# A change to a kernel

A Trainium2 kernel in raw Bass. Each change is traced through the code before it is run; then its result is given, and at the end why.

## The inputs

From the reference program:

~~~python
kernel_name = 'mk_adj_ffn_d1_adj_r2_488191'
_drawn_inputs = setup_inputs
def setup_inputs(seed: int=0):
    np.random.seed(seed)
    _w = jnp.asarray
    def _rec_inputs():
        import jax
        import jax.numpy as jnp
        _gk = jax.random.key(seed)
        x = -0.0005207 + 1.001 * jax.random.normal(jax.random.fold_in(_gk, 1), (8192, 128), jnp.float32)
        _a = jax.random.bernoulli(jax.random.fold_in(_gk, 2), 0.000488281, (8192, 8192))
        _a = jnp.logical_or(_a, jnp.eye(8192, dtype=bool))
        _af = _a.astype(jnp.float32)
        _af = _af / jnp.maximum(_af.sum(-1, keepdims=True), 1.0)
        adj = _af
        return (x, adj)
    x, adj = _rec_inputs()
    def _L0_gnn_setup():
        import jax, jax.numpy as jnp
        import numpy as np
        N = 4096
        IN_DIM = 128
        OUT_DIM = 128
        key = jax.random.key(seed)
        k1, k2, k3 = jax.random.split(key, 3)
        features = jax.random.normal(k1, (N, IN_DIM), dtype=jnp.float32)
        A = jax.random.uniform(k2, (N, N), dtype=jnp.float32)
        A = A / jnp.sum(A, axis=-1, keepdims=True)
        weight = jax.random.normal(k3, (IN_DIM * 2, OUT_DIM), dtype=jnp.float32) * np.sqrt(6.0 / (IN_DIM * 2 + OUT_DIM))
        bias = jnp.zeros((OUT_DIM,), dtype=jnp.float32)
        return {'features': features, 'A': A, 'weight': weight, 'bias': bias}
    _L0_gnn_all = _L0_gnn_setup()
    _L0_gnn_in = {k: v for k, v in _L0_gnn_all.items() if k in ('weight', 'bias')}
    del _L0_gnn_all
    def _L0_ffn_setup():
        import jax, jax.numpy as jnp
        import numpy as np
        C = 128
        HID = 512
        E = 8
        TEMP = 1.0
        key = jax.random.key(seed)
        ks = jax.random.split(key, 7)
        x = jax.random.normal(ks[0], (8, 8192, C), dtype=jnp.float32)
        W1 = jax.random.normal(ks[1], (C, HID), dtype=jnp.float32) * 0.02
        b1 = jnp.zeros((HID,), dtype=jnp.float32)
        Wg = jax.random.normal(ks[2], (HID, E), dtype=jnp.float32) * 0.02
        bg = jnp.zeros((E,), dtype=jnp.float32)
        Wd = jax.random.normal(ks[3], (E, HID, C), dtype=jnp.float32) * 0.02
        bd = jnp.zeros((E, C), dtype=jnp.float32)
        return {'x': x, 'W1': W1, 'b1': b1, 'Wg': Wg, 'bg': bg, 'Wd': Wd, 'bd': bd}
    _L0_ffn_all = _L0_ffn_setup()
    _L0_ffn_in = {k: v for k, v in _L0_ffn_all.items() if k in ('W1', 'b1', 'Wg', 'bg', 'Wd', 'bd')}
    del _L0_ffn_all
    return {'x': x, 'adj': adj, 'L0_gnn_weight': _L0_gnn_in['weight'], 'L0_gnn_bias': _L0_gnn_in['bias'], 'L0_ffn_W1': _L0_ffn_in['W1'], 'L0_ffn_b1': _L0_ffn_in['b1'], 'L0_ffn_Wg': _L0_ffn_in['Wg'], 'L0_ffn_bg': _L0_ffn_in['bg'], 'L0_ffn_Wd': _L0_ffn_in['Wd'], 'L0_ffn_bd': _L0_ffn_in['bd']}
def setup_inputs(seed=0):
    import zlib
    import numpy as np
    out = dict(_drawn_inputs(seed))
    spreads = {'L0_gnn_bias': (0.0, 0.1),
     'L0_ffn_b1': (0.0, 0.8),
     'L0_ffn_bg': (0.0, 0.628),
     'L0_ffn_bd': (0.0, 0.8)}
    factors = {'L0_ffn_W1': 7.651, 'L0_ffn_Wg': 7.237, 'L0_ffn_Wd': 8.0}
    for name, (base, spread) in spreads.items():
        noise = np.random.default_rng([zlib.crc32(name.encode()), seed]).standard_normal(out[name].shape)
        drawn = base * np.exp(spread * noise) if base else spread * noise
        out[name] = jnp.asarray(drawn.astype(out[name].dtype))
    for name, factor in factors.items():
        out[name] = (out[name] * factor).astype(out[name].dtype)
    return out
~~~

## The kernel

This version passes the check below. Parts that the changes do not touch are left out, as marked.

~~~python
from contextlib import ExitStack
import concourse.bass as bass
from concourse import mybir
F32 = mybir.dt.float32
F32R = mybir.dt.float32r
BF16 = mybir.dt.bfloat16
I32 = mybir.dt.int32
U32 = mybir.dt.uint32
ALU = mybir.AluOpType
ACT = mybir.ActivationFunctionType
AX_X = mybir.AxisListType.X
P = 128
N = 8192
D = 128
HID = 512
E = 8
BT = 4
BN = BT * P
NB = N // BN
KH = HID // P
G = 4
NC = N // P // G
RAW = 4
HC = 2
GH = G // HC
NH = NC * HC
HL = 4
XS = 4
REGION = N + P
ROW = D + 4
DUMMY = E * REGION
MAXT = N // P + E
assert MAXT % 24 == 0
PAIRS = MAXT // 2
EPS = 1e-5
PASS = 4
RING = 6
EARLY = (N - 2 * BN - E * (P - 1)) // P // 24 * 24
C_ID, C_TRI, C_ONE = 0, P, 2 * P
C_IOTA = 3 * P
C_BASE = C_IOTA + E
C_HALF = C_BASE + E + 1
C_E = C_HALF + BT
C_P = C_E + BT * E
C_J = C_P + 1
C_ROW0 = C_J + MAXT
C_UPTO = C_ROW0 + P
C_MEAN = C_UPTO + E * E
C_QUARTER = C_MEAN + BT
C_EPS = C_QUARTER + BT
C_LEN = C_EPS + BT
def kernel_body(nc, x, adj, w12, gnn_b, w1, b1, wg, bg, wd, bd, consts, tokens, out):
    with ExitStack() as ctx:
        def sb(name, shape, dt=F32, stack=ctx):
            return stack.enter_context(nc.sbuf_tensor(name, shape, dt))
        def sem(name):
            return ctx.enter_context(nc.semaphore(name))
        buckets = nc.dram_tensor("buckets", [DUMMY + P, ROW], F32, kind="Internal").ap()
        ps = ctx.enter_context(nc.psum_tensor("ps", [P, 8, 512], F32))
        AGG, TB, HB, GB, ZB = 0, 2, 3, 5, (6, 3)
# ... lines 61 to 80 left out
        zh = sb("zh", [P, N], F32R, one)
# ... lines 82 to 131 left out
        wd2 = sb("wd2", [P, KH * E, 2, D], F32R, two)
# ... lines 133 to 161 left out
        wd_in, bd_in, wdh_done, wdl_done = sem("wd_in"), sem("bd_in"), sem("wdh_done"), sem("wdl_done")
# ... lines 163 to 169 left out
        def ln_index(q):
            return q + NC
        def load_rows(eng, k, i, ts=range(2)):
            for t in ts:
                r = eng.value_load(tab[0:1, 0, bass.ds(i * 2 + t, 1)], min_val=0, max_val=DUMMY)
                eng.dma_start(rows2[:, k, t, :], buckets[bass.ds(r, P), :]).then_inc(rows_in[k], 16)
        def pad_regions(eng, experts):
            for e in experts:
                r = eng.value_load(padslot[0:1, e:e + 1], min_val=0, max_val=DUMMY)
                eng.dma_start(buckets[bass.ds(r, P), :], padrows[:]).then_inc(padded, 16)
# ... lines 180 to 182 left out
            def load_x(slot_, g):
                sp.dma_start(xg[:, slot_, :], x[bass.ds(g * P, P), :]).then_inc(xg_in[slot_], 16)
            def load_chunk(b, c):
                if not (isinstance(b, int) and b == 0 and c < RAW):
                    sp.wait_ge(lo_done, b * NH + (c - RAW + 1) * HC)
                sp.dma_start(raw[:, c % RAW, :, :].rearrange("p h n -> p (h n)"), adj[bass.ds((b * NC + c) * P, P), :]).then_inc(raw_in[c % RAW], 16)
# ... lines 189 to 203 left out
                    sp.wait_ge(xn_done, g - XS + 1)
                    load_x(g % XS, g)
            def block_loads(b, s):
                for c in range(NC):
                    load_chunk(b, c)
                    if c == 0:
                        if isinstance(b, int):
                            sp.wait_ge(xn_done, NC)
                            if b >= 3:
                                sp.wait_ge(x2_done, b - 2)
                        else:
                            sp.wait_ge(x2_done, b - 2)
                        load_x(s, b - 1)
            block_loads(1, 0)
            block_loads(2, 1)
            with sp.Fori(1, NB // 2 - 1) as i:
                block_loads(i * 2 + 1, 0)
                block_loads(i * 2 + 2, 1)
            block_loads(NB - 1, 0)
            sp.wait_ge(x2_done, NB - 2)
            load_x(1, NB - 1)
            sp.wait_ge(pad_done, 1)
            sp.dma_start(buckets[DUMMY:DUMMY + P, :], padrows[:]).then_inc(padded, 16)
            sp.wait_ge(lo_done, NB * NH - (RAW - 2) * HC)
            sp.dma_start(wdraw[:], wd).then_inc(wd_in, 16)
            sp.wait_ge(part_done, NB * NH)
            sp.dma_start(bdb[:], bd.partition_broadcast(P)).then_inc(bd_in, 16)
            sp.wait_ge(early_done, 1)
            sp.wait_ge(scattered, 16 * BT * (NB - 2))
            for k in range(RING):
                load_rows(sp, k, k)
            def later_rows(i, pads=False):
                for k in range(RING):
                    sp.wait_ge(o_done[k], i)
                    load_rows(sp, k, i * RING + k)
                    if pads:
                        pad_regions(sp, range(k * E // RING, (k + 1) * E // RING))
            sp.wait_ge(padslot_done, 1)
            later_rows(1, pads=True)
            with sp.Fori(2, EARLY // 2 // RING) as i:
                later_rows(i)
            sp.wait_ge(tab_done, 1)
            sp.wait_ge(scattered, 16 * BT * NB)
            sp.wait_ge(padded, 16 * (E + 1))
            with sp.Fori(EARLY // 2 // RING, PAIRS // RING) as i:
                later_rows(i)
        @block.scalar
        def _(act):
            def split_hi(b, c):
                act.wait_ge(raw_in[c % RAW], (b * (NC // RAW) + c // RAW + 1) * 16)
                for h in range(HC):
                    j = c * HC + h
                    if not (isinstance(b, int) and b == 0 and j < HL):
                        act.wait_ge(part_done, b * NH + (j - HL + 1))
                    act.copy(hi[:, j % HL, :], raw[:, c % RAW, h, :]).then_inc(hi_done, 1)
            def start_apply(g):
                act.wait_ge(nm_done, g + 1)
                if g >= 2:
                    act.wait_ge(xnt_done, g - 1)
                for t in range(BT):
                    last = act.activation(xn[:, g % 2, t, :], xg[:, g % XS, t * D:(t + 1) * D], ACT.Identity,
                                          bias=nm[:, g % 2, t:t + 1], scale=rs[:, g % 2, t:t + 1])
                last.then_inc(xn_done, 1)
            def turned_copy(g):
                act.wait_ge(xnt_done, g + 1)
                if g >= 1:
                    act.wait_ge(zu_done, g)
                act.copy(turned[:], ps[:, TB, :]).then_inc(turned_done, 1)
            def z_hi(g):
                act.wait_ge(zu_done, g + 1)
                act.copy(zh[:, g * BN:(g + 1) * BN].rearrange("p (t d) -> p t d", t=BT),
                         ps[:, ZB[g % 2]:ZB[g % 2] + 2, :].rearrange("p a (b d) -> p (a b) d", b=4)[:, 1::2, :]
                         ).then_inc(zh_done, 1)
            start_apply(0)
            act.dma_start(gbb[:], gnn_b.partition_broadcast(P)).then_inc(gb_in, 16)
            turned_copy(0)
            start_apply(1)
            start_apply(2)
            z_hi(0)
            turned_copy(1)
            split_hi(0, 0)
            start_apply(3)
            for c in range(NC):
                if c + 1 < NC:
                    z_hi(c + 1)
                if c + 2 < NC:
                    turned_copy(c + 2)
                if c + 1 < NC:
                    split_hi(0, c + 1)
                if c + 4 < NC:
                    start_apply(c + 4)
            act.wait_ge(w1_in, 16)
            act.copy(w1h[:], w1raw).then_inc(w1h_done, 1)
            act.wait_ge(w_in, 16 * 4)
            def aggregate_copy(q, s):
                act.wait_ge(part_done, q * NH + NH)
                act.copy(turned[:], ps[:, AGG + s, :]).then_inc(agt_done, 1)
            def ln_hi(q):
                act.wait_ge(xnt_done, ln_index(q) + 1)
                act.copy(xh[:], ps[:, TB, :]).then_inc(xh_done, 1)
            def block_norm(q, s):
                act.wait_ge(nm_done, ln_index(q) + 1)
                for t in range(BT):
                    last = act.activation(xn[:, 0, t, :], rows[:, s, t, 0:D], ACT.Identity,
                                          bias=nm[:, 0, t:t + 1], scale=rs[:, 0, t:t + 1])
                last.then_inc(xn_done, 1)
            def gelu(q, h):
                act.wait_ge(h_done, q * KH + (h + 1))
                act.activation(hid[:, h, :], ps[:, HB + h % 2, :], ACT.Gelu, bias=b1c[:, h:h + 1]).then_inc(gelu_done, 1)
            def behind(q, s, c):
                if c == 1:
                    aggregate_copy(q, s)
                if c == 7:
                    block_norm(q, s)
                if c == 10:
                    ln_hi(q)
                if c == 13:
                    gelu(q, 0)
                    gelu(q, 1)
                if c == 15:
                    gelu(q, 2)
                    gelu(q, 3)
            def body(b, s):
                for c in range(NC):
                    behind(b - 1, 1 - s, c)
                    split_hi(b, c)
            body(1, 1)
            with act.Fori(1, NB // 2) as i:
                body(i * 2, 0)
                body(i * 2 + 1, 1)
            def ln_hi2(i, s):
                act.wait_ge(t2_done, i + 1)
                act.copy(xh2[:, s, :], ps[:, T2B + s, 0:2 * P]).then_inc(xh2_done, 1)
            def hidden_hi(i, s):
                act.wait_ge(h2_done, i + 1)
                if not (isinstance(i, int) and i < 2):
                    act.wait_ge(hl_done, i * 2 - 2)
                for h in range(KH):
                    act.activation(hid2[:, s, h, :], ps[:, H2B + 2 * s + h // 2, (h % 2) * 2 * P:(h % 2 + 1) * 2 * P],
                                   ACT.Gelu, bias=b1c[:, h:h + 1]).then_inc(gelu2_done, 1)
                    if h == 2:
                        act.wait_ge(gelu2_done, i * KH + 2)
                        if not (isinstance(i, int) and i < 2):
                            act.wait_ge(y_done, i - 1)
                        act.copy(hh[:, s, 0:2, :], hid2[:, s, 0:2, :]).then_inc(hh_done, 1)
                act.wait_ge(gelu2_done, i * KH + KH)
                act.copy(hh[:, s, 2:4, :], hid2[:, s, 2:4, :]).then_inc(hh_done, 1)
            for c in range(NC):
                behind(NB - 1, (NB - 1) % 2, c)
                if c == 1:
                    act.wait_ge(wd_in, 16)
                    for k in range(KH):
                        ks = slice(k * E, (k + 1) * E)
                        act.copy(wd2[:, ks, 0, :], wdraw[:].rearrange("p (k d) -> p k d", d=D)[:, ks, :]).then_inc(wdh_done, 1)
                if c == 7:
                    act.wait_ge(bd_in, 16)
                    act.copy(bd2[:, :, 0, :], bdb[:].rearrange("p (e d) -> p e d", d=D)).then_inc(bdh_done, 1)
                    act.copy(pick0[:], cst[:, C_ROW0:C_ROW0 + P]).then_inc(pick_in, 1)
                if c == 13:
                    ln_hi2(0, 0)
            ln_hi2(1, 1)
            hidden_hi(0, 0)
            ln_hi2(2, 0)
            hidden_hi(1, 1)
            with act.Fori(1, PAIRS // 2 - 1) as i:
                ln_hi2(i * 2 + 1, 1)
                hidden_hi(i * 2, 0)
                ln_hi2(i * 2 + 2, 0)
                hidden_hi(i * 2 + 1, 1)
            ln_hi2(PAIRS - 1, 1)
            hidden_hi(PAIRS - 2, 0)
            hidden_hi(PAIRS - 1, 1)
        @block.vector
        def _(dve):
            def split_lo(b, c):
                for h in range(HC):
                    j = c * HC + h
                    dve.wait_ge(hi_done, b * NH + (j + 1))
                    nc.vector.tensor_tensor(lo[:, j % HL, :], raw[:, c % RAW, h, :], hi[:, j % HL, :].bitcast(F32),
                                            ALU.subtract).then_inc(lo_done, 1)
            def ln_stats(n, tile, v=0):
                for t in range(BT):
                    last = nc.vector.bn_stats(st[:, v, t, :], tile(t))
                last.then_inc(bn_done, 1)
            def ln_scalars(n, v=0):
                dve.wait_ge(rs_done, n + 1)
                nc.vector.scalar_tensor_tensor(out=nm[:, v, :], in0=ms[:, v, :], scalar=-0.5, in1=rs[:, v, :],
                                               op0=ALU.mult, op1=ALU.mult).then_inc(nm_done, 1)
            def x_tile(g):
                return lambda t: xg[:, g % XS, t * D:(t + 1) * D]
            def start_stats(g):
                dve.wait_ge(xg_in[g % XS], 16 * (g // XS + 1))
                ln_stats(g, x_tile(g), g % 2)
            def z_lo(g):
                dve.wait_ge(zh_done, g + 1)
                if g == 0:
                    dve.wait_ge(gb_in, 16)
                zu = ps[:, ZB[g % 2]:ZB[g % 2] + 2, :].rearrange("p a (b d) -> p (a b) d", b=4)
                nc.vector.tensor_tensor(u[:, g * BN:(g + 1) * BN].rearrange("p (t d) -> p t d", t=BT), zu[:, 0::2, :],
                                        gbb[:].unsqueeze(1).to_broadcast([P, BT, D]), ALU.add)
                sl = slice(g * BN, (g + 1) * BN)
                nc.vector.tensor_tensor(zl[:, sl].rearrange("p (t d) -> p t d", t=BT), zu[:, 1::2, :],
                                        zh[:, sl].bitcast(F32).rearrange("p (t d) -> p t d", t=BT),
                                        ALU.subtract).then_inc(zl_done, 1)
            start_stats(0)
            dve.wait_ge(cst_in, 16)
            nc.vector.tensor_copy(tri[:], cst[:, C_TRI:C_TRI + P])
            nc.vector.tensor_copy(ones[:], cst[:, C_ONE:C_ONE + P])
            nc.vector.tensor_copy(run[:], cst[:, C_BASE:C_BASE + E + 1])
            start_stats(1)
            ln_scalars(0, 0)
            start_stats(2)
            ln_scalars(1, 1)
            start_stats(3)
            ln_scalars(2, 0)
            z_lo(0)
            for c in range(NC):
                if c == 0:
                    ln_scalars(3, 1)
                split_lo(0, c)
                if c == 0:
                    start_stats(4)
                if c + 1 < NC:
                    z_lo(c + 1)
                if c + 4 < NC:
                    ln_scalars(c + 4, c % 2)
                if c + 5 < NC:
                    start_stats(c + 5)
            dve.wait_ge(w1h_done, 1)
            nc.vector.tensor_tensor(w1l[:], w1raw, w1h[:].bitcast(F32), ALU.subtract).then_inc(w1l_done, 1)
            def residual(q, s):
                dve.wait_ge(ag_turned, q + 1)
                nc.vector.tensor_tensor(pre[:], ps[:, TB, :], u[:, bass.ds(q * BN, BN)], ALU.add).then_inc(pre_done, 1)
                if isinstance(q, int):
                    dve.wait_ge(xg_in[s], 16 * (NC // XS + q // 2 + 1))
                dve.wait_ge(pre_done, q + 1)
                if not (isinstance(q, int) and q < 2):
                    dve.wait_ge(scattered, (q - 1) * (16 * BT))
                nc.vector.scalar_tensor_tensor(out=rows[:, s, :, 0:D], in0=pre[:].rearrange("p (t d) -> p t d", t=BT),
                                               scalar=0.0, in1=xg[:, s, :].rearrange("p (t d) -> p t d", t=BT),
                                               op0=ALU.max, op1=ALU.add).then_inc(x2_done, 1)
            def x2_tile(s):
                return lambda t: rows[:, s, t, 0:D]
            def ln_lo(q, s):
                dve.wait_ge(xh_done, q + 1)
                nc.vector.tensor_tensor(xl[:], ps[:, TB, :], xh[:].bitcast(F32), ALU.subtract).then_inc(xl_done, 1)
            def row_scalars(q, s):
                dve.wait_ge(nm_done, ln_index(q) + 1)
                nc.vector.tensor_copy(rows[:, s, :, D], rs[:, 0, :])
                nc.vector.tensor_copy(rows[:, s, :, D + 1], nm[:, 0, :])
            def behind(q, s, c, xcount):
                if c == 4:
                    dve.wait_ge(xg_in[s], xcount)
                    residual(q, s)
                if c == 5:
                    dve.wait_ge(x2_done, q + 1)
                    ln_stats(ln_index(q), x2_tile(s))
                if c == 6:
                    ln_scalars(ln_index(q))
                if c == 7:
                    row_scalars(q, s)
                if c == 11:
                    ln_lo(q, s)
            def route(r, s, c):
                four = ps[:, GB, 0:BT * E].rearrange("p (t e) -> p t e", t=BT)
                iota = cst[:, C_IOTA:C_IOTA + E].unsqueeze(1).to_broadcast([P, BT, E])
                if c == 7:
                    dve.wait_ge(w_in, 16 * 4)
                    dve.wait_ge(gate_done, r + 1)
                    nc.vector.tensor_tensor(lg[:], four, bgb[:].unsqueeze(1).to_broadcast([P, BT, E]),
                                            ALU.add).then_inc(lg_done, 1)
                if c == 8:
                    dve.wait_ge(lg_done, r + 1)
                    nc.vector.tensor_reduce(mx[:], lg[:], AX_X, ALU.max).then_inc(mx_done, 1)
                    dve.wait_ge(mx_done, r + 1)
                    nc.vector.tensor_tensor(df[:], lg[:], mx[:].unsqueeze(2).to_broadcast([P, BT, E]),
                                            ALU.subtract).then_inc(df_done, 1)
                if c == 9:
                    dve.wait_ge(df_done, r + 1)
                    nc.vector.tensor_scalar(cand[:], df[:], 0.0, float(E), ALU.is_lt, ALU.mult).then_inc(less_done, 1)
                    dve.wait_ge(less_done, r + 1)
                    nc.vector.tensor_tensor(cand[:], cand[:], iota, ALU.add).then_inc(cand_done, 1)
                    dve.wait_ge(cand_done, r + 1)
                    nc.vector.tensor_reduce(first[:], cand[:], AX_X, ALU.min).then_inc(first_done, 1)
                if c == 10:
                    dve.wait_ge(first_done, r + 1)
                    nc.vector.tensor_tensor(oh[:], iota, first[:].unsqueeze(2).to_broadcast([P, BT, E]),
                                            ALU.is_equal).then_inc(oh_done, 1)
                if c == 12:
                    dve.wait_ge(ex_done, r + 1)
                    nc.vector.tensor_reduce(sm[:], ex[:], AX_X, ALU.add).then_inc(sum_done, 1)
                    dve.wait_ge(sum_done, r + 1)
                    nc.vector.reciprocal(rows[:, s, :, D + 2], sm[:]).then_inc(prob_done, 1)
                if c == 13:
                    dve.wait_ge(count_done, r + 1)
                    nc.vector.tensor_tensor(place[:], four, run[:, 0:E].unsqueeze(1).to_broadcast([P, BT, E]),
                                            ALU.add).then_inc(at_done, 1)
                    nc.vector.tensor_copy(rows[:, s, :, D + 3].bitcast(I32), tok[:, bass.ds(r * BT, BT)])
                if c == 14:
                    dve.wait_ge(at_done, r + 1)
                    nc.vector.tensor_tensor(place[:], place[:], oh[:], ALU.mult).then_inc(pick_done, 1)
                    nc.vector.tensor_tensor(run[:, 0:E], run[:, 0:E], ps[:, GB, BT * E:(BT + 1) * E],
                                            ALU.add).then_inc(run_done, 1)
                    dve.wait_ge(pick_done, r + 1)
                    nc.vector.tensor_reduce(slotf[:], place[:], AX_X, ALU.add).then_inc(slotf_done, 1)
                    dve.wait_ge(slotf_done, r + 1)
                    nc.vector.tensor_copy(slot[:, s, :], slotf[:]).then_inc(slot_done, 1)
            def body(b, s, xcount, routed=True):
                for c in range(NC):
                    behind(b - 1, 1 - s, c, xcount)
                    if routed:
                        route(b - 2, s, c)
                    split_lo(b, c)
            starts = NC // XS
            body(1, 1, 16 * (starts + 1), routed=False)
            with dve.Fori(1, NB // 2) as i:
                body(i * 2, 0, (i + starts) * 16)
                body(i * 2 + 1, 1, (i + (starts + 1)) * 16)
            steps = [0]
            def then(ins):
                ins.then_inc(step_done, 1)
                steps[0] += 1
                dve.wait_ge(step_done, steps[0])
            def tiles_of_experts(slack):
                then(nc.vector.tensor_tensor(nt[:], run[:, 0:E], cst[:, C_BASE:C_BASE + E], ALU.subtract))
                then(nc.vector.tensor_scalar(cnt[:], nt[:], float(slack), None, ALU.add))
                then(nc.vector.tensor_scalar(cnt2[:], cnt[:], 7, None, ALU.arith_shift_right))
                then(nc.vector.tensor_copy(nt[:], cnt2[:]))
            def ends():
                then(nc.vector.tensor_tensor(upto[:], cst[:, C_UPTO:C_UPTO + E * E].rearrange("p (a b) -> p a b", a=E),
                                             nt[:].unsqueeze(1).to_broadcast([P, E, E]), ALU.mult))
                then(nc.vector.tensor_reduce(end[:], upto[:], AX_X, ALU.add))
            def experts_of_tiles(n, hops):
                then(nc.vector.tensor_tensor(past[:, 0:n], cst[:, C_J:C_J + n].unsqueeze(2).to_broadcast([P, n, E]),
                                             end[:].unsqueeze(1).to_broadcast([P, n, E]), ALU.is_ge))
                nc.vector.tensor_reduce(ej[:, 0:n], past[:, 0:n], AX_X, ALU.add)
                then(nc.vector.tensor_tensor(pastn[:, 0:n], past[:, 0:n], hops[:].unsqueeze(1).to_broadcast([P, n, E]),
                                             ALU.mult))
            def offsets_of_tiles(n, lead):
                then(nc.vector.tensor_reduce(sj[:, 0:n], pastn[:, 0:n], AX_X, ALU.add))
                nc.vector.tensor_scalar(used[:, 0:n], ej[:, 0:n], float(E), float(P), ALU.is_lt, ALU.mult)
                then(nc.vector.tensor_tensor(sj[:, 0:n], cst[:, C_J:C_J + n], sj[:, 0:n], ALU.subtract))
                then(nc.vector.scalar_tensor_tensor(out=sj[:, 0:n], in0=sj[:, 0:n], scalar=lead, in1=used[:, 0:n],
                                                    op0=ALU.add, op1=ALU.mult))
            def rows_of_tiles(first, n, done):
                then(nc.vector.scalar_tensor_tensor(out=rj[:, 0:n], in0=ej[:, 0:n], scalar=float(REGION),
                                                    in1=sj[:, 0:n], op0=ALU.mult, op1=ALU.add))
                nc.vector.tensor_copy(tab[:, 0, first:first + n], rj[:, 0:n])
                then(nc.vector.tensor_scalar(ej[:, 0:n], ej[:, 0:n], float(E - 1), float(2 * D), ALU.min, ALU.mult))
                nc.vector.tensor_copy(tab[:, 1, first:first + n], ej[:, 0:n]).then_inc(done, 1)
            def early_table(part):
                if part == 0:
                    tiles_of_experts(0)
                    ends()
                if part == 1:
                    experts_of_tiles(EARLY, nt)
                if part == 2:
                    offsets_of_tiles(EARLY, 0.0)
                    rows_of_tiles(0, EARLY, early_done)
                if part == 3:
                    then(nc.vector.tensor_tensor(start[:], end[:], nt[:], ALU.subtract))
                    then(nc.vector.tensor_scalar(start[:], start[:], float(EARLY), None, ALU.min))
                    then(nc.vector.scalar_tensor_tensor(out=taken[:], in0=end[:], scalar=float(EARLY), in1=start[:],
                                                        op0=ALU.min, op1=ALU.subtract))
            def late_table(part):
                if part == 0:
                    tiles_of_experts(P - 1)
                if part == 1:
                    then(nc.vector.tensor_copy(jumps[:], nt[:]))
                    then(nc.vector.tensor_tensor(nt[:], nt[:], taken[:], ALU.subtract))
                    ends()
                if part == 2:
# ... lines 576 to 581 left out
            def normalise2(i, k, rcount):
                dve.wait_ge(rows_in[k], rcount)
                if not (isinstance(i, int) and i < 2):
                    dve.wait_ge(t2_done, i - 1)
                for t in range(2):
                    last = nc.vector.tensor_scalar(tail0[:, k % 2, t * D:(t + 1) * D], rows2[:, k, t, 0:D],
                                                   rows2[:, k, t, D:D + 1], rows2[:, k, t, D + 1:D + 2],
                                                   ALU.mult, ALU.add)
                last.then_inc(n2_done, 1)
            def ln_lo2(i, s):
                dve.wait_ge(xh2_done, i + 1)
                nc.vector.tensor_tensor(xl2[:, s, :], ps[:, T2B + s, 0:2 * P], xh2[:, s, :].bitcast(F32),
                                        ALU.subtract).then_inc(xl2_done, 1)
            def hidden_lo(i, s):
                for j in range(2):
                    js = slice(j * KH // 2, (j + 1) * KH // 2)
                    dve.wait_ge(hh_done, i * 2 + (j + 1))
                    nc.vector.tensor_tensor(hl[:, s, js, :], hid2[:, s, js, :], hh[:, s, js, :].bitcast(F32),
                                            ALU.subtract).then_inc(hl_done, 1)
# ... lines 601 to 618 left out
            def wd_lo(k):
                ks = slice(k * E, (k + 1) * E)
                dve.wait_ge(wdh_done, k + 1)
                nc.vector.tensor_tensor(wd2[:, ks, 1, :], wdraw[:].rearrange("p (k d) -> p k d", d=D)[:, ks, :],
                                        wd2[:, ks, 0, :].bitcast(F32), ALU.subtract).then_inc(wdl_done, 1)
# ... lines 624 to 648 left out
            def steps2(i, r, k, c_ok=True, n_ok=True, t_ok=True, h_ok=True, ocount=None):
                if t_ok:
                    ln_lo2(i + 2, k % 2)
                if n_ok:
                    normalise2(i + 3, (k + 3) % RING, (r + (k + 3) // RING + 1) * 32)
                if c_ok:
                    combine(i - 1, (k - 1) % RING, ocount)
                if h_ok:
                    hidden_lo(i + 1, (k + 1) % 2)
            def o_count(r, k):
                return r * (32 * RING // 2) + 32 * ((k - 3) // 2 + 1)
# ... lines 660 to 677 left out
                steps2(i, last_r, k, n_ok=i + 3 < PAIRS, t_ok=i + 2 < PAIRS, h_ok=i + 1 < PAIRS,
                       ocount=o_count(last_r, k))
            combine(PAIRS - 1, RING - 1, o_count(last_r, RING))
        @block.gpsimd
        def _(pool):
            def rstd(n, v=0):
                pool.wait_ge(bn_done, n + 1)
                nc.gpsimd.tensor_tensor(ms[:, v, :], st[:, v, :, 1], st[:, v, :, 4], ALU.add)
                nc.gpsimd.tensor_tensor(md[:], st[:, v, :, 1], st[:, v, :, 4], ALU.subtract)
                nc.gpsimd.tensor_tensor(vs[:], st[:, v, :, 2], st[:, v, :, 5], ALU.add).then_inc(parts_done, 1)
                pool.wait_ge(parts_done, n + 1)
                nc.gpsimd.tensor_tensor(md2[:], md[:], md[:], ALU.mult)
                nc.gpsimd.tensor_tensor(ve[:], vs[:], cst[:, C_MEAN:C_MEAN + BT], ALU.mult).then_inc(var_done, 1)
                pool.wait_ge(var_done, n + 1)
                nc.gpsimd.tensor_tensor(md[:], md2[:], cst[:, C_QUARTER:C_QUARTER + BT], ALU.mult)
                nc.gpsimd.tensor_tensor(vs[:], ve[:], cst[:, C_EPS:C_EPS + BT], ALU.add).then_inc(md_done, 1)
                pool.wait_ge(md_done, n + 1)
                nc.gpsimd.tensor_tensor(ve[:], md[:], vs[:], ALU.add).then_inc(ve_done, 1)
                pool.wait_ge(ve_done, n + 1)
                nc.gpsimd.tensor_tensor(rs[:, v, :], ve[:], cst[:, C_HALF:C_HALF + BT], ALU.pow).then_inc(rs_done, 1)
            def exps(r):
                pool.wait_ge(df_done, r + 1)
                nc.gpsimd.tensor_tensor(ex[:].rearrange("p t e -> p (t e)"), cst[:, C_E:C_E + BT * E],
                                        df[:].rearrange("p t e -> p (t e)"), ALU.pow).then_inc(ex_done, 1)
            def scatter(r, s):
                pool.wait_ge(cst_in, 16)
                pool.wait_ge(slot_done, r + 1)
                pool.wait_ge(prob_done, r + 1)
                for t in range(BT):
                    nc.gpsimd.indirect_dma_start(
                        out=buckets, out_offset=bass.IndirectOffsetOnAxis(ap=slot[:, s, t:t + 1], axis=0),
                        in_=rows[:, s, t, :], in_offset=None).then_inc(scattered, 16)
            nc.gpsimd.memset(padrows[:, 0:D + 3], 0.0)
            nc.gpsimd.memset(padrows[:, D + 3:ROW].bitcast(I32), N).then_inc(pad_done, 1)
            pool.wait_ge(cst_in, 16)
            for g in range(NC):
                if g >= 2:
                    pool.wait_ge(xn_done, g - 1)
                rstd(g, g % 2)
            rstd(ln_index(0))
            with pool.Fori(1, NB // 2) as i:
                for s in range(2):
                    r = i * 2 + (s - 2)
                    rstd(ln_index(r + 1))
                    exps(r)
                    scatter(r, s)
            rstd(ln_index(NB - 1))
            exps(NB - 2)
            scatter(NB - 2, 0)
            exps(NB - 1)
            scatter(NB - 1, 1)
            def store(r, k):
                pool.wait_ge(cst_in, 16)
                pool.wait_ge(o_done[k], r)
                for t in range(2):
                    nc.gpsimd.indirect_dma_start(
                        out=out, out_offset=bass.IndirectOffsetOnAxis(
                            ap=ids[:, k % 2, t:t + 1], axis=0),
                        in_=o2[:, k % 2, t, :], in_offset=None,
                        bounds_check=N - 1, oob_is_err=False).then_inc(stored[k % 2], 16)
            with pool.Fori(1, PAIRS // RING + 1) as i:
                for k in range(RING):
                    store(i, k)
            pool.wait_ge(stored[0], 16 * PAIRS)
            pool.wait_ge(stored[1], 16 * PAIRS)
        @block.tensor
        def _(pe):
            def split_product(dst, ah, al, bh, bl, start, stop):
                nc.tensor.matmul(dst, ah, bh, start=start, stop=False)
                nc.tensor.matmul(dst, ah, bl, start=False, stop=False)
                return nc.tensor.matmul(dst, al, bh, start=False, stop=stop)
            def chunk(b, s, c):
                for j in range(c * HC, (c + 1) * HC):
                    pe.wait_ge(lo_done, b * NH + (j + 1))
                    for g in range(GH):
                        k = j * GH + g
                        zs, ns = slice(k * P, (k + 1) * P), slice(g * BN, (g + 1) * BN)
                        last = split_product(ps[:, AGG + s, :], zh[:, zs], zl[:, zs], hi[:, j % HL, ns],
                                             lo[:, j % HL, ns], start=(k == 0), stop=(k == G * NC - 1))
                    last.then_inc(part_done, 1)
            def turn_norm(n, v=0):
                pe.wait_ge(xn_done, n + 1)
                for t in range(BT):
                    last = nc.tensor.transpose(ps[:, TB, t * P:(t + 1) * P], xn[:, v, t, :], ident)
                last.then_inc(xnt_done, 1)
            def z_and_u(g):
                pe.wait_ge(turned_done, g + 1)
                if g >= 2:
                    pe.wait_ge(zl_done, g - 1)
                for t in range(BT):
                    last = nc.tensor.matmul(ps[:, ZB[g % 2] + t // 2, (t % 2) * 2 * D:(t % 2 + 1) * 2 * D],
                                            turned[:, t * P:(t + 1) * P], w12s[:], start=True, stop=True)
                last.then_inc(zu_done, 1)
            pe.wait_ge(cst_in, 16)
            turn_norm(0, 0)
            pe.wait_ge(w12_in, 16)
            z_and_u(0)
            turn_norm(1, 1)
            pe.wait_ge(turned_done, 2)
            turn_norm(2, 0)
            z_and_u(1)
            for c in range(NC):
                pe.wait_ge(zl_done, c + 1)
                chunk(0, 0, c)
                if c + 3 < NC:
                    pe.wait_ge(turned_done, c + 3)
                    turn_norm(c + 3, (c + 3) % 2)
                if c + 2 < NC:
                    z_and_u(c + 2)
            def behind(q, s, c):
                if c == 2:
                    pe.wait_ge(agt_done, q + 1)
                    for t in range(BT):
                        last = nc.tensor.transpose(ps[:, TB, t * P:(t + 1) * P], turned[:, t * P:(t + 1) * P], ident)
                    last.then_inc(ag_turned, 1)
                if c == 8:
                    turn_norm(ln_index(q))
                if c in (11, 13):
                    for h in range(c - 11, c - 9):
                        pe.wait_ge(xl_done, q + 1)
                        if c == 13:
                            pe.wait_ge(gelu_done, q * KH + (h - 1))
                        hs = slice(h * P, (h + 1) * P)
                        split_product(ps[:, HB + h % 2, :], w1h[:, hs], w1l[:, hs], xh[:], xl[:],
                                      start=True, stop=True).then_inc(h_done, 1)
            def gate_and_count(r, c):
                if 2 <= c < 2 + KH:
                    h = c - 2
                    pe.wait_ge(w_in, 16 * 4)
                    pe.wait_ge(gelu_done, r * KH + (h + 1))
                    for t in range(BT):
                        last = nc.tensor.matmul(ps[:, GB, t * E:(t + 1) * E], hid[:, h, t * P:(t + 1) * P],
                                                wgs[:, h, :], start=(h == 0 and t == 0), stop=(h == KH - 1),
                                                skip_group_check=True)
                    if h == KH - 1:
                        last.then_inc(gate_done, 1)
                if c == 11:
                    pe.wait_ge(oh_done, r + 1)
                    flat = oh[:].rearrange("p t e -> p (t e)")
                    nc.tensor.matmul(ps[:, GB, 0:BT * E], tri[:], flat, start=True, stop=False, skip_group_check=True)
                    for t in range(1, BT):
                        nc.tensor.matmul(ps[:, GB, t * E:BT * E], ones[:], flat[:, 0:(BT - t) * E],
                                         start=False, stop=False, skip_group_check=True)
                    for t in range(BT):
                        last = nc.tensor.matmul(ps[:, GB, BT * E:(BT + 1) * E], ones[:], oh[:, t, :],
                                                start=False, stop=(t == BT - 1), skip_group_check=True)
                    last.then_inc(count_done, 1)
            def body(b, s, counted=True):
                for c in range(NC):
                    behind(b - 1, 1 - s, c)
                    if counted:
                        gate_and_count(b - 2, c)
                    chunk(b, s, c)
            pe.wait_ge(w1l_done, 1)
            body(1, 1, counted=False)
            with pe.Fori(1, NB // 2) as i:
                body(i * 2, 0)
                body(i * 2 + 1, 1)
            def turn2(i, s):
                pe.wait_ge(n2_done, i + 1)
                for t in range(2):
                    last = nc.tensor.transpose(ps[:, T2B + s, t * P:(t + 1) * P], tail0[:, s, t * D:(t + 1) * D], ident)
                last.then_inc(t2_done, 1)
            def hidden2(i, s):
                pe.wait_ge(xl2_done, i + 1)
                if not (isinstance(i, int) and i < 2):
                    pe.wait_ge(gelu2_done, i * KH - KH)
                for h in range(KH):
                    hs = slice(h * P, (h + 1) * P)
                    last = split_product(ps[:, H2B + 2 * s + h // 2, (h % 2) * 2 * P:(h % 2 + 1) * 2 * P],
                                         w1h[:, hs], w1l[:, hs], xh2[:, s, :], xl2[:, s, :], start=True, stop=True)
                last.then_inc(h2_done, 1)
            def expert(i, s, es):
                pe.wait_ge(hl_done, i * 2 + 1)
                if not (isinstance(i, int) and i < 2):
                    pe.wait_ge(out_done, i - 1)
                for t in range(2):
                    e = es[t]
                    both = ps[:, YB + s, t * 2 * D:(t + 1) * 2 * D]
                    upper = ps[:, YB + s, t * 2 * D:t * 2 * D + D]
                    ts = slice(t * P, (t + 1) * P)
                    for k in range(KH):
                        if t == 0 and k == KH // 2:
                            pe.wait_ge(hl_done, i * 2 + 2)
                        wk = wd2[:, k * E:(k + 1) * E, :, :].rearrange("p e h d -> p (e h d)")
                        nc.tensor.matmul(both, hh[:, s, k, ts], wk[:, bass.ds(e, 2 * D)], start=(k == 0), stop=False)
                        nc.tensor.matmul(upper, hl[:, s, k, ts], wk[:, bass.ds(e, D)], start=False, stop=False)
                    last = nc.tensor.matmul(both, pick0[:], bd2[:].rearrange("p e h d -> p (e h d)")[:, bass.ds(e, 2 * D)],
                                            start=False, stop=True)
                last.then_inc(y_done, 1)
            for c in range(NC):
                behind(NB - 1, 1, c)
                gate_and_count(NB - 2, c)
                if c == 11:
                    turn2(0, 0)
            turn2(1, 1)
            hidden2(0, 0)
            pe.wait_ge(run_done, NB - 1)
            for c in range(2 + KH):
                gate_and_count(NB - 1, c)
            pe.wait_ge(xl2_done, 1)
            turn2(2, 0)
            pe.wait_ge(gelu_done, NB * KH)
            hidden2(1, 1)
            def experts_of(i, n):
                _, es = nc.values_load_multi_w_load_instructions(
                    tab[0:1, 1, bass.ds(i * 2, 2 * n)], engines=[mybir.EngineType.PE], min_val=0, max_val=(E - 1) * 2 * D,
                    skip_runtime_bounds_check_because="the table holds min(e, E - 1) * 2 * D, e a sum of comparisons")
                return es
            def steps2(i, s, es, t_ok=True, h_ok=True):
                expert(i, s, es)
                if h_ok:
                    hidden2(i + 2, s)
                if t_ok:
                    pe.wait_ge(xl2_done, i + 2)
                    turn2(i + 3, 1 - s)
            def pass2(i, first=False, last=False):
                es = experts_of(i, PASS)
                for k in range(PASS):
                    if first and k == 1:
                        gate_and_count(NB - 1, 11)
                        pe.wait_ge(run_done, NB)
                    steps2(i + k, k % 2, es[2 * k:2 * k + 2], t_ok=not last or k + 3 < PASS,
                           h_ok=not last or k + 2 < PASS)
            pe.wait_ge(wdl_done, KH)
            pe.wait_ge(bdl_done, 1)
            pe.wait_ge(pick_in, 1)
            pe.wait_ge(early_done, 1)
            pass2(0, first=True)
# ... lines 907 to 931 left out
def kernel(**inputs):
# ... lines 933 to 953 left out
    args = [nc.dram_tensor(f"in_{k}", v.shape, mybir.dt.from_np(v.dtype), kind="ExternalInput").ap()
# ... lines 955 to 957 left out
    out = nc.dram_tensor("out", (N, D), F32, kind="ExternalOutput").ap()
# ... lines 959 to 962 left out
~~~

## The check

Each version is built for the chip and then run in the instruction-level simulator with its race detector on. The run must end, and the outputs must be finite and agree with the reference within bounds. A version can fail by a data race, a semaphore race, a deadlock, NaN or inf, wrong values, a read of memory that it has not written, or a refusal by the build. The simulator fills memory that was never written with NaN and refuses most reads of bytes that still belong to an earlier tile.

## Change 1, to the kernel above

~~~diff
--- before.py
+++ after.py
@@ -311,13 +311,13 @@
                 act.wait_ge(h_done, q * KH + (h + 1))
                 act.activation(hid[:, h, :], ps[:, HB + h % 2, :], ACT.Gelu, bias=b1c[:, h:h + 1]).then_inc(gelu_done, 1)
             def behind(q, s, c):
-                if c == 1:
+                if c == 2:
                     aggregate_copy(q, s)
-                if c == 7:
+                if c == 8:
                     block_norm(q, s)
-                if c == 10:
+                if c == 11:
                     ln_hi(q)
-                if c == 13:
+                if c == 14:
                     gelu(q, 0)
                     gelu(q, 1)
                 if c == 15:
@@ -350,7 +350,7 @@
                 act.copy(hh[:, s, 2:4, :], hid2[:, s, 2:4, :]).then_inc(hh_done, 1)
             for c in range(NC):
                 behind(NB - 1, (NB - 1) % 2, c)
-                if c == 1:
+                if c == 2:
                     act.wait_ge(wd_in, 16)
                     for k in range(KH):
                         ks = slice(k * E, (k + 1) * E)
@@ -452,17 +452,16 @@
                 nc.vector.tensor_copy(rows[:, s, :, D], rs[:, 0, :])
                 nc.vector.tensor_copy(rows[:, s, :, D + 1], nm[:, 0, :])
             def behind(q, s, c, xcount):
-                if c == 4:
+                if c == 5:
                     dve.wait_ge(xg_in[s], xcount)
                     residual(q, s)
-                if c == 5:
                     dve.wait_ge(x2_done, q + 1)
                     ln_stats(ln_index(q), x2_tile(s))
-                if c == 6:
+                if c == 7:
                     ln_scalars(ln_index(q))
-                if c == 7:
+                if c == 8:
                     row_scalars(q, s)
-                if c == 11:
+                if c == 12:
                     ln_lo(q, s)
             def route(r, s, c):
                 four = ps[:, GB, 0:BT * E].rearrange("p (t e) -> p t e", t=BT)
@@ -785,15 +784,15 @@
                 if c + 2 < NC:
                     z_and_u(c + 2)
             def behind(q, s, c):
-                if c == 2:
+                if c == 3:
                     pe.wait_ge(agt_done, q + 1)
                     for t in range(BT):
                         last = nc.tensor.transpose(ps[:, TB, t * P:(t + 1) * P], turned[:, t * P:(t + 1) * P], ident)
                     last.then_inc(ag_turned, 1)
-                if c == 8:
+                if c == 9:
                     turn_norm(ln_index(q))
-                if c in (11, 13):
-                    for h in range(c - 11, c - 9):
+                if c in (12, 13):
+                    for h in range((c - 12) * 2, (c - 12) * 2 + 2):
                         pe.wait_ge(xl_done, q + 1)
                         if c == 13:
                             pe.wait_ge(gelu_done, q * KH + (h - 1))
~~~

### Trace

1. Hunks in order.
   - ACT `behind`: `aggregate_copy` goes from c=1 to 2 (reads bank AGG+s, writes `turned`, `agt_done`). `block_norm` goes 7 to 8 (`rows`, `nm`, `rs`, `xn`). `ln_hi` goes 10 to 11 (bank TB, `xh`). `gelu` 0 and 1 go 13 to 14 (banks HB, `hid`).
   - ACT tail: the `wd2` upper copies go 1 to 2.
   - DVE `behind`: `residual` goes 4 to 5 and joins `ln_stats`; `ln_scalars` 6 to 7; `row_scalars` 7 to 8; `ln_lo` 11 to 12.
   - PE `behind`: turning the aggregate goes 2 to 3, `turn_norm` 8 to 9, and the hidden products from c=11 (h=0,1) to c=12; h=2,3 stay at c=13.

2. Constants: NC=16, NB=16, HC=2, NH=32, HL=4, KH=4. At c=12, `range((c - 12) * 2, (c - 12) * 2 + 2)` gives 0,1; at c=13 it gives 2,3. All four h remain, in the same order. The c=13 wait `q * KH + (h - 1)` asks for 1 and 2 gelus of the block, so the count is unchanged.

3. Does the tighter schedule make a cycle with the split pipeline? `split_hi(b,c)` needs `part_done` up to j-3, so its second half needs chunk c-2 finished. DVE at c needs ACT at c, and PE at c needs DVE at c. At b=1, q=0: ACT c=2 needs `part_done` 32, which block 0 supplied. PE c=3 needs that copy. DVE c=5 needs `ag_turned` from PE c=3, and PE reaches it with splits 0 to 2 only. DVE c=5 raises `bn_done`; Pool's `rstd` raises `rs_done`; DVE c=7 raises `nm_done`; ACT c=8 raises `xn_done`; PE c=9 raises `xnt_done`; ACT c=11 raises `xh_done`; DVE c=12 raises `xl_done`; PE c=12 consumes it. Each arrow points to a place whose own prerequisites are earlier chunks.

4. The sharpest point is PE c=13, which waits for gelus that ACT now issues at c=14. Before c=14 ACT must finish `split_hi(b,13)`: j=26 and 27 need `part_done` b*32+23 and +24, which chunk 11 gives. PE has passed chunk 12 by then. `gelu(q,0)` and `gelu(q,1)` need `h_done` 1 and 2, issued at PE c=12. h=2 then proceeds after gelu 0 at the latest by `gelu_done` q*4+1, and h=3 after gelu 1. ACT `split_hi(b,14)` needs +25 and +26, from chunk 12, so it does not need chunk 13. ACT c=15 needs `h_done` 3 and 4 from PE c=13. No cycle. A middle trip b=8 shifts every count alike.

5. Can banks HB (3,4) be overwritten early? h=2 on bank 3 waits for gelu 0 and h=3 on bank 4 for gelu 1. The next block's h=0,1 at c=12 follow `gate_and_count(r, c)` at c=2..5, whose `gelu_done` waits reach r*4+4 with r=b-2, exactly the previous q. Body 1 has no gate; there PE has passed `zl_done` 16, which covers the start's ACT and DVE reads of banks 3 and 4. The Trainium skill's PSUM page makes two engines on one bank × quadrant a collision even at different addresses, so this is the needed form of order, and it holds.

6. Bank TB (2): PE turns at c=3 after the previous block's `xl_done` (waited at c=12), so `ln_hi` and `ln_lo` of q-1 are over. `residual` reads TB at c=5 behind `ag_turned`. `turn_norm` at c=9 overwrites it only after `xn_done`, which descends from `nm_done`, `rs_done`, `bn_done`, `x2_done`, `pre_done`. The hidden products do not touch TB. Clean.

7. `turned`, `xh`, `xl`, `xn`, `hid`: ACT writes `turned` for q after `part_done` (q+1)*32, later in PE order than the q-1 transposes. The Trainium skill's TensorE page has matmuls complete in program order, so that count covers them. `xh` is written after `xnt_done` of q, which PE raises after q-1's products; `xl` follows `xh_done`. `xn` slot 0 is rewritten only after ACT has seen the previous `xnt_done`. `hid` is rewritten after `h_done` of the new block, later than the gate matmuls that read the old values.

8. DVE merge at c=5: is a same-engine read of just-written `rows` now unguarded? `dve.wait_ge(x2_done, q + 1)` still stands between the write and `ln_stats`, which closes the hazard that the skill's VectorE page warns of. `pre` keeps `pre_done`. `rows` slot 1-s keeps its `scattered` wait, (q-1)*64, in `residual`, before `row_scalars` at c=8. `route` works on the other slot. `row_scalars` waits for `nm_done`.

9. xg: SP's `load_x(s, b - 1)` waits for `x2_done` b-2, so the earlier user b-3 is finished; the move by one chunk inside body b-2 changes nothing. Pool does `rstd(r+1)` before `exps(r)`, and DVE does stats at c=5 before `df` at c=8, so Pool's order still fits. The `scattered` wait concerns r up to q-2, scattered with slots from the preceding body.

10. Tail, ACT order: `ln_hi2(0, 0)` stays at c=13 and now precedes gelu 0 and 1 of block 15. It needs `t2_done` 1, from `turn2(0,0)` at PE c=11. On PE the products at c=12 now follow `turn2`. Could `turn2` need these products? It needs `n2_done` 1 from DVE. The DVE tail loop is left out, but the printed DVE helpers wait on no `h_done`, and DVE's c=12 `ln_lo` needs only ACT c=11, in front of `ln_hi2`. PE c=12 then supplies gelu 0 and 1 at ACT c=14. No cycle on the printed lines.

11. Tail banks: T2B, H2B and YB are in left-out constants. `hidden2(1, 1)` still waits for `gelu_done` NB*KH, and `hidden2(0, 0)` for `xl2_done`. The swap does leave `xl2_done` no longer implying gelu 0 and 1 of block 15; but PE itself passed `gelu_done` 15*4+2 at c=13 (h=3), so the order against those two is still there.

12. Tail SBUF reuse: `wd2` (stack two) may lie over `zh` (stack one). The copies at c=2 still follow `aggregate_copy(15)`, which waits for `part_done` 512, so all chunk reads are over. `wd_lo` waits for `wdh_done`. This pair was moved together.

13. The block at c=7 (`bd2`, `pick0`) was not moved, while `block_norm` now comes after it. So these writes lose their order after `nm_done`, hence after `residual(15)`. Would they overlap something `residual` reads? `bd_in` follows `part_done` 512 in SP, and ACT also passed `part_done` 512, so chunk operands `zh`, `zl`, `hi`, `lo` are dead. `u`, `pre`, `xg` or `rows` sharing those bytes would matter. Their allocation lines are left out; `wd2` was already written with no order against `residual(15)`, which suggests that reuse rests on chunk completion. Similarly, a left-out DVE step at c=4 would lose `ag_turned`. Both are residual risks, not findings.

14. Weighing: the main pipeline shows no cycle, every count keeps its meaning, and no bank or buffer loses its ordering on printed lines. The riskiest access is the c=13 product of h=2 into bank 3 while ACT's gelu 0 sits one chunk later; `pe.wait_ge(gelu_done, q * KH + (h - 1))` and chunk 11's `part_done` close it. The unseen tail allocations leave some doubt. The forecast is a pass.

Verdict before the run: it passes the check (chance of passing: 83 in 100).

### Result

The version passed the check. It also gave the right result on a Trainium2 chip.

## Why change 1 passed

A near version failed with a data race:

~~~text
RaceCondition: Single-core race (core 0)
WRITE(wd2) without proper synchronization with prior op READ(zh) which is PE instruction #3814, but this WRITE is only synchronized with PE instructions through #3812.
Prior Instruction I-5629 :  PE Matmult out=[dt.float32@ps_set+512:[[4096, 128], [1, 512]]] in=[dt.float32r@lo_set:[[4096, 128], [1, 512]], dt.float32r@zh_set+7168:[[8192, 128], [1, 128]]] start_tensor_calc=False stop_tensor_calc=False tile_size=(128, 128) tile_position=(0, 0) 
Current Instruction I-2378 : ACT TensorCopy out=[dt.float32r@wd2_set+6144:[[8192, 128], [256, 8], [1, 128]]] in=[dt.float32@wdraw_set+3072:[[4096, 128], [1, 1024]]]  update:S[wdh_done]++1
~~~

From that version to this one:

~~~diff
--- before.py
+++ after.py
@@ -351,5 +351,5 @@
             for c in range(NC):
                 behind(NB - 1, (NB - 1) % 2, c)
-                if c == 1:
+                if c == 2:
                     act.wait_ge(wd_in, 16)
                     for k in range(KH):
~~~

The easiest place to break is the tail. There `wd2` is written over storage that block 15's matmuls still read as `zh`; the near message shows this overlap.

In this version both moves land on c=2. `behind` runs first, so `aggregate_copy(15)` executes `act.wait_ge(part_done, q * NH + NH)`, a wait for 512. Every chunk product of every block is then finished before the first `wd2` copy.

In the near version the copies stayed under `if c == 1:` while the aggregate copy had gone to c=2. The strongest `part_done` wait ACT had passed by then was `split_hi(15, 15)`'s for j=31: 15*32+28 = 508. The copies' own `act.wait_ge(wd_in, 16)` rests on SP's wait for `lo_done` 508, which says nothing about the last matmuls. The message matches: ACT I-2378 writes `wd2` against PE I-5629's read of `zh`, with PE ordered only through #3812 while the read is #3814.

The rest of the shift keeps its order: gelu 0 and 1 at c=14 need only products issued at c=12, and `split_hi(b, 14)` needs only chunk 12. The deciding rule comes from code and message: a buffer reused by another engine needs a wait that covers its last reader.

The trace in hindsight. The forecast was right. Step 12 decided it: it placed the `wd2` copies behind `aggregate_copy(15)` and its wait for 512, and the near message confirms the suspected overlap with `zh`. Step 14 ranked the bank 3 product as riskiest; the near run points to step 12's access instead, though the line it cites for bank 3 does close that one.

Steps 10, 11 and 13 rested partly on left-out lines: the DVE tail loop, the tail bank constants, and what `bd2` and `pick0` share. The passing run settles these, and the imagined DVE step at c=4, for the checker; the correct chip result is agreement in that run only.

To carry over. When a pipeline step that contains a semaphore wait is moved later, list the writes to reused storage that followed it on that engine, and check that each still comes after a wait reaching the old buffer's last reader.
